# A change to a kernel

A Trainium2 kernel in Tile for eight cores. Each change is traced through the code before it is run; then its result is given, and at the end why.

## The inputs

From the reference program:

~~~python
kernel_name = 'mk_prb_d1_jaxref_r8_792660'
~~~

The reference program's inputs, by name, type and shape, before any split over the cores:

~~~text
L0_attn_resid: bfloat16 [4, 1024, 256]
L0_attn_norm_w: bfloat16 [256]
L0_attn_skip_w: bfloat16 [512, 256]
L0_attn_in_w: bfloat16 [512, 256]
L0_attn_conv_w: bfloat16 [512, 4]
L0_attn_conv_b: bfloat16 [512]
L0_attn_wd1: bfloat16 [128, 512]
L0_attn_wd2: bfloat16 [512, 128]
L0_attn_wd2_b: bfloat16 [512]
L0_attn_wB: bfloat16 [16, 512]
L0_attn_wC: bfloat16 [16, 512]
L0_attn_A_log: bfloat16 [512, 16]
L0_attn_W_D: bfloat16 [512]
L0_attn_out_w: bfloat16 [256, 512]
L0_ffn_Wr: bfloat16 [256, 8]
L0_ffn_W1: bfloat16 [8, 256, 512]
L0_ffn_V1: bfloat16 [8, 256, 512]
L0_ffn_W2: bfloat16 [8, 512, 256]
~~~

## The kernel

This version passes the check below. Lines that stand in the diff are not repeated here, as marked.

~~~python
import concourse.bass as bass
import concourse.tile as tile
from concourse import mybir
from concourse.libnrt import PhysicalAddress, get_dma_mask_from_physical, logical_to_physical_core_id
F32 = mybir.dt.float32
BF16 = mybir.dt.bfloat16
U32 = mybir.dt.uint32
ACT = mybir.ActivationFunctionType
ALU = mybir.AluOpType
AX = mybir.AxisListType
ET = mybir.EngineType
L = 1024
D = 256
E = 512
EH = 256
N = 16
NE = 8
FF = 512
EPS = 1e-5
CHUNKS = [(0, 256), (256, 512), (768, 256)]
NCH = len(CHUNKS)
NG = 4
def input_shard_spec():
    return {
        "L0_attn_resid": (("core_a", "core_b"), None, None),
        "L0_attn_skip_w": ("hbm", None),
        "L0_attn_wd2": ("hbm", None),
        "L0_attn_wd2_b": ("hbm",),
        "L0_attn_A_log": ("hbm", None),
        "L0_attn_W_D": ("hbm",),
    }
def kernel(tc, ins, outs):
    from contextlib import ExitStack
    with ExitStack() as st:
        _body(tc, ins, outs, st)
def _body(tc, ins, outs, st):
    nc = tc.nc
    out = outs[0]
    x_in = ins["L0_attn_resid"]
    pid = nc.partition_id()
    j = pid % 2
    def pool(name, bufs=1):
        return st.enter_context(tc.sbuf_pool(name=name, bufs=bufs))
    def psum(name, bufs):
        return st.enter_context(tc.psum_pool(name=name, bufs=bufs))
    cp = pool("const")
# ... lines 47 to 52 stand in the diff
    dgp = pool("dgp", 5)
    dr = st.enter_context(tc.tile_pool(name="dram", bufs=1, space=bass.MemoryType.DRAM))
    ps_mm = psum("psmm", 2)
    ps_o = psum("pso", 2)
# ... lines 57 to 74 stand in the diff
    adma = nc.scalar.dma_start
    xa = ctile([128, 8, D], BF16, "xa")
    xv = x_in[0].rearrange("(i p) d -> p i d", p=128)
    inw = ctile([128, 4, D], BF16, "inw")
    nw = ctile([128, 2], BF16, "nw")
    cw = ctile([128, 4, 4], BF16, "cw")
    alog = ctile([128, 2, N], BF16, "alog")
    cb = ctile([128, 4], BF16, "cb")
    wd1 = ctile([128, E], BF16, "wd1")
    wbc = ctile([32, E], BF16, "wbc")
    wd2 = ctile([128, 2, 128], BF16, "wd2")
    wd2b = ctile([128, 2], BF16, "wd2b")
    skw = ctile([128, 2, D], BF16, "skw")
    wD = ctile([128, 2], BF16, "wD")
    xo = ctile([128, 4, D], BF16, "xo")
    wr = ctile([128, 2, NE], BF16, "wr")
    outw = ctile([128, 2, E], BF16, "outw")
    dma(out=xa[:, 0:2, :], in_=xv[:, 0:2, :])
    adma(out=inw[:], in_=ins["L0_attn_in_w"].rearrange("(i p) d -> p i d", p=128))
    dma(out=nw[:], in_=ins["L0_attn_norm_w"].rearrange("(k p) -> p k", p=128))
    adma(out=cw[:], in_=ins["L0_attn_conv_w"].rearrange("(i p) k -> p i k", p=128))
    dma(out=xa[:, 2:8, :], in_=xv[:, 2:8, :])
    adma(out=wd1[:], in_=ins["L0_attn_wd1"][:, :])
    for c, (t0, n) in enumerate(CHUNKS):
        k = n // 256
        i0 = t0 // 256
        dma(out=xo[:, i0:i0 + k, :],
            in_=x_in[0, bass.ds(j * (n // 2) + t0, n // 2), :].rearrange("(i p) d -> p i d", p=128))
    dma(out=cb[:], in_=ins["L0_attn_conv_b"].rearrange("(i p) -> p i", p=128))
    dma(out=wbc[0:16, :], in_=ins["L0_attn_wB"][:, :])
    dma(out=wbc[16:32, :], in_=ins["L0_attn_wC"][:, :])
    dma(out=wd2[:], in_=ins["L0_attn_wd2"].rearrange("(i p) r -> p i r", p=128))
    dma(out=wd2b[:], in_=ins["L0_attn_wd2_b"].rearrange("(i p) -> p i", p=128))
    dma(out=alog[:], in_=ins["L0_attn_A_log"].rearrange("(i p) n -> p i n", p=128))
    dma(out=skw[:], in_=ins["L0_attn_skip_w"].rearrange("(i p) d -> p i d", p=128))
    dma(out=wD[:], in_=ins["L0_attn_W_D"].rearrange("(i p) -> p i", p=128))
    dma(out=wr[:], in_=ins["L0_ffn_Wr"].rearrange("(k p) e -> p k e", p=128))
    dma(out=outw[:], in_=ins["L0_attn_out_w"].rearrange("(i p) e -> p i e", p=128))
    irep = ctile([128, 128, NG], BF16, "irep")
    nc.gpsimd.memset(irep[:], 1.0)
    nc.gpsimd.affine_select(out=irep[:], in_=irep[:], compare_op=ALU.is_equal, fill=0.0,
                            base=0, pattern=[[-1, 128], [0, NG]], channel_multiplier=1)
    ones = ctile([128, 128], BF16, "ones")
    nc.vector.memset(ones[:], 1.0)
    zero = ctile([128, 512], BF16, "zero")
    nc.vector.memset(zero[:], 0.0)
    epsb = ctile([128, 1], F32, "epsb")
    nc.vector.memset(epsb[:], EPS)
    eps2b = ctile([128, 1], F32, "eps2b")
    nc.vector.memset(eps2b[:], EPS * EPS)
    iota8 = ctile([128, 4, 8], F32, "iota8")
    for e in range(8):
        nc.gpsimd.memset(iota8[:, :, e:e + 1], float(e))
    xin = ctile([128, 4, 3 + L], BF16, "xin")
    nc.gpsimd.memset(xin[:, :, 0:3], 0.0)
    def mm512():
        return ps_mm.tile([128, 512], F32, name="mm", tag="mm")
    def mmb():
        return ps_mm.tile([128, 1024], BF16, name="mmb", tag="mm")
    pw = ps_y.tile([128, 512], F32, name="pw", tag="py")
    for _ in range(10):
        nc.tensor.matmul(pw[:], lhsT=zero[:, 0:128], rhs=zero[:], start=True, stop=True)
    negA = ctile([128, 2, N], F32, "negA")
    def prep_negA():
        nc.scalar.activation(negA[:], alog[:], ACT.Exp)
        nc.vector.tensor_scalar(negA[:], negA[:], -1.0, None, op0=ALU.mult)
    mva = ctile([128, 8, 2], F32, "mva")
    s12 = ctile([128, 8], F32, "s12")
    rnT = ctile([128, 2, L], BF16, "rnT")
    rn = xa
    def stats(mv, xt, i):
        stt = sm.tile([128, nc.vector.BN_STATS_DIM], F32, name=f"bnst{i % 2}")
        nc.vector.bn_stats(stt[:], xt[:, i, :])
        nc.vector.bn_aggr(mv[:, i, :], stt[:])
    def front_ln_a(b0, b1):
        for i in range(b0, b1):
# ... lines 151 to 167 stand in the diff
    nc.vector.tensor_copy(cwf[:], cw[:])
    cbf = ctile([128, 4], F32, "cbf")
    wd2bf = ctile([128, 2], F32, "wd2bf")
    wDf = ctile([128, 2], F32, "wDf")
    inwT = ctile([128, 2, E], BF16, "inwT")
    skwT = ctile([128, 2, EH], BF16, "skwT")
    dcw = ctile([128, 4, 4, 128], BF16, "dcw")
    wd1T = ctile([128, 4, 128], BF16, "wd1T")
    wbcT = ctile([128, 4, 32], BF16, "wbcT")
    wd2T = ctile([128, EH], BF16, "wd2T")
    dwD = ctile([128, 2, 128], BF16, "dwD")
    def prep_inw():
        for kk in range(2):
            pt = mmb()
            for i in range(4):
                nc.tensor.transpose(pt[:, i * 128:(i + 1) * 128], inw[:, i, kk * 128:(kk + 1) * 128], ident[:])
            nc.scalar.activation(inwT[:, kk, :], pt[:, 0:512], ACT.Copy, scale=nwf[:, kk:kk + 1])
# ... lines 185 to 191 stand in the diff
        for i in range(4):
            nc.tensor.transpose(pt[:, i * 128:(i + 1) * 128], wd1[:, i * 128:(i + 1) * 128], ident[:])
            nc.tensor.transpose(pt[:, 512 + i * 32:512 + (i + 1) * 32], wbc[:, i * 128:(i + 1) * 128], ident[0:32, 0:32])
        nc.scalar.copy(wd1T[:].rearrange("p i r -> p (i r)"), pt[:, 0:512])
        nc.scalar.copy(wbcT[:].rearrange("p i r -> p (i r)"), pt[:, 512:640])
        pt = mmb()
        for i in range(2):
            nc.tensor.transpose(pt[:, i * 128:(i + 1) * 128], wd2[:, i, :], ident[:])
        for kk in range(2):
            for i in range(2):
                nc.tensor.transpose(pt[:, 256 + (2 * kk + i) * 128:256 + (2 * kk + i + 1) * 128],
                                    skw[:, i, kk * 128:(kk + 1) * 128], ident[:])
        nc.scalar.copy(wd2T[:], pt[:, 0:256])
        for kk in range(2):
            nc.scalar.activation(skwT[:, kk, :], pt[:, 256 + kk * 256:512 + kk * 256], ACT.Copy, scale=nwf[:, kk:kk + 1])
        nc.vector.tensor_copy(wd2bf[:], wd2b[:])
        nc.vector.tensor_copy(wDf[:], wD[:])
        for i in range(2):
            nc.vector.tensor_scalar(dwD[:, i, :], ident[:], wDf[:, i:i + 1], None, op0=ALU.mult)
    carry = ctile([128, N, 2], F32, "carry")
    cdram = dr.tile([N, L], BF16, name="cdram")
    class Front:
        pass
    ft = {}
    def ftile(c, shape, dt, name):
        key = (name, c % 2)
        if key not in ft:
            ft[key] = pool(f"ft_{name}{c % 2}")
        return ft[key].tile(shape, dt, name=f"{name}{c % 2}")
    def front_steps(c):
        t0, n = CHUNKS[c]
        nb = n // 128
        fr = Front()
        fr.c = c
        steps = []
        def alloc():
            fr.xc = ftile(c, [128, 4, n], BF16, "xc")
            fr.g = ftile(c, [128, 2, n], BF16, "g")
            fr.r = ftile(c, [128, n], BF16, "r")
            fr.dl = ftile(c, [128, 2, n], F32, "dl")
            fr.ct = ftile(c, [16, n], BF16, "ct")
            fr.cbc = []
            fr.dg = []
            fr.bn = ftile(c, [128, nb, N], BF16, "bn")
            fr.u = ftile(c, [128, 2, n], BF16, "u")
            fr.uT = ftile(c, [128, nb, EH], BF16, "uT")
        def inproj(i):
            if i == 0:
                alloc()
            p = mm512()
# ... lines 242 to 248 stand in the diff
                nc.tensor.matmul(p[:, 0:n], lhsT=dcw[:, i, k, :], rhs=xin[:, i, t0 + k:t0 + k + n],
                                 start=k == 0, stop=k == 3)
            nc.scalar.activation(fr.xc[:, i, :], p[:, 0:n], ACT.Silu, bias=cbf[:, i:i + 1])
        def skip(i):
            p = mm512()
            for kk in range(2):
                nc.tensor.matmul(p[:, 0:n], lhsT=skwT[:, kk, i * 128:(i + 1) * 128], rhs=rnT[:, kk, t0:t0 + n],
                                 start=kk == 0, stop=kk == 1)
            nc.scalar.activation(fr.g[:, i, :], p[:, 0:n], ACT.Silu)
        def rproj():
            p = mm512()
            for i in range(4):
                nc.tensor.matmul(p[:, 0:n], lhsT=wd1T[:, i, :], rhs=fr.xc[:, i, :], start=i == 0, stop=i == 3)
            nc.vector.tensor_copy(fr.r[:], p[:, 0:n])
        def cproj():
            p = mm512()
            for i in range(4):
                nc.tensor.matmul(p[0:16, 0:n], lhsT=wbcT[:, i, 16:32], rhs=fr.xc[:, i, :], start=i == 0, stop=i == 3)
            nc.vector.tensor_copy(fr.ct[:], p[0:16, 0:n])
            dma(out=cdram[:, t0:t0 + n], in_=fr.ct[:])
            for k in range(N // NG):
                t = cbp.tile([128, NG, n], BF16, name="cbc")
                dma(out=t[:], in_=cdram[k * NG:(k + 1) * NG, t0:t0 + n].unsqueeze(0).to_broadcast([128, NG, n]))
                fr.cbc.append(t)
        def bproj():
            p = mm512()
            for b in range(nb):
                for i in range(4):
# ... lines 277 to 287 stand in the diff
            shp = [128, nb, 128, NG]
            nc.vector.tensor_tensor(t[:], irep[:].unsqueeze(1).to_broadcast(shp),
                                    fr.bn[:, :, k * NG:(k + 1) * NG].unsqueeze(2).to_broadcast(shp), op=ALU.mult)
            fr.dg.append(t)
        def utr():
            pt = mmb()
            for b in range(nb):
# ... lines 295 to 305 stand in the diff
    class Scan:
        def __init__(self, fr):
            self.fr = fr
# ... lines 309 to 314 stand in the diff
            n = CHUNKS[self.fr.c][1]
            while self.next_exp <= min(upto, N - 1):
                p = self.next_exp
                for i in range(2):
                    da = dap.tile([128, 512], F32, name="da")
# ... lines 320 to 347 stand in the diff
            while self.acc_done <= min(upto, N - 1):
                p = self.acc_done
                if p == 0:
                    for i in range(2):
                        self.py.append(ps_y.tile([128, 512], F32, name="py", tag="py"))
                        nc.tensor.matmul(self.py[i][:, 0:n], lhsT=dwD[:, i, :],
                                         rhs=fr.xc[:, bass.ds(j * 2 + i, 1), :].rearrange("p a t -> p (a t)"), start=True, stop=False)
                q = self.qs.pop(p)
                for i in range(2):
                    nc.tensor.matmul(self.py[i][:, 0:n], lhsT=ident[:], rhs=q[:, i, :], start=False, stop=p == N - 1)
                if p == N - 1:
                    for i in range(2):
                        nc.vector.tensor_tensor(y2s[fr.c][:, :, i, :], self.py[i][:, 0:n].rearrange("p (h t) -> p h t", h=2),
                                                fr.g[:, i, :].rearrange("p (h t) -> p h t", h=2), op=ALU.mult)
                self.acc_done += 1
    xnT = ctile([128, 2, 512], BF16, "xnT")
    res = ctile([128, 4, D], F32, "res")
    cmbc = ctile([128, NE, 512], BF16, "cmbc")
    mvo = ctile([128, 4, 2], F32, "mvo")
    s1o = ctile([128, 4], F32, "s1o")
    def moe_ln():
        for i in range(4):
# ... lines 370 to 376 stand in the diff
        mv, s1 = mvo, s1o
        a1 = sm.tile([128, 4], F32, name="a1")
        b1 = sm.tile([128, 4], F32, name="b1")
        nc.vector.tensor_scalar(a1[:], s1[:], 1.0, None, op0=ALU.add)
        nc.vector.tensor_mul(b1[:], mv[:, :, 0], s1[:])
# ... lines 382 to 388 stand in the diff
        pt = mmb()
        for kk in range(2):
# ... lines 391 to 397 stand in the diff
                nc.tensor.transpose(pt[:, kk * 512 + i * 128:kk * 512 + (i + 1) * 128],
                                    xn[:, i, kk * 128:(kk + 1) * 128], ident[:])
        nc.scalar.copy(xnT[:].rearrange("p k t -> p (k t)"), pt[:])
    def moe_prep_b():
        mv, s1 = mvo, s1o
        p = mm512()
        for kk in range(2):
            nc.tensor.matmul(p[:, 32:40], lhsT=ones[:], rhs=wr[:, kk, :], start=kk == 0, stop=kk == 1)
        for i in range(4):
            for kk in range(2):
                nc.tensor.matmul(p[:, i * 8:(i + 1) * 8], lhsT=xrT[:, kk, i * 128:(i + 1) * 128], rhs=wr[:, kk, :],
                                 start=kk == 0, stop=kk == 1)
        pc = sm.tile([128, 5, NE], F32, name="pc")
        nc.vector.tensor_copy(pc[:].rearrange("p a e -> p (a e)"), p[:, 0:40])
        bc = [128, 4, NE]
        t = sm.tile(bc, F32, name="lgt")
        nc.vector.tensor_tensor(t[:], pc[:, 4:5, :].to_broadcast(bc), mv[:, :, 0:1].to_broadcast(bc), op=ALU.mult)
        nc.vector.tensor_sub(t[:], pc[:, 0:4, :], t[:])
        nc.vector.tensor_tensor(lg[:], t[:], s1[:].unsqueeze(2).to_broadcast(bc), op=ALU.mult)
        mx = sm.tile([128, 4], F32, name="mx")
        nc.vector.reduce_max(mx[:], lg[:], axis=AX.X)
        nc.vector.tensor_sub(lg[:], lg[:], mx[:].unsqueeze(2).to_broadcast(bc))
        nc.scalar.activation(ex[:], lg[:], ACT.Exp)
    def moe_prep_c():
        ng = sm.tile([128, 4, NE], F32, name="ng")
        nc.vector.tensor_scalar(ng[:], ex[:], -1.0, None, op0=ALU.mult)
        idx = sm.tile([128, 4, 8], U32, name="idx")
        m8 = sm.tile([128, 4, 8], F32, name="m8")
        for i in range(4):
            nc.vector.max(m8[:, i, :], ng[:, i, :])
            nc.vector.max_index(idx[:, i, :], m8[:, i, :], ng[:, i, :])
        idf = sm.tile([128, 4, 8], F32, name="idf")
        nc.vector.tensor_copy(idf[:], idx[:])
        ka = sm.tile([128, 4, NE], F32, name="ka")
        kb = sm.tile([128, 4, NE], F32, name="kb")
        nc.vector.tensor_tensor(ka[:], iota8[:], idf[:, :, 0:1].to_broadcast([128, 4, NE]), op=ALU.is_equal)
        nc.vector.tensor_tensor(kb[:], iota8[:], idf[:, :, 1:2].to_broadcast([128, 4, NE]), op=ALU.is_equal)
        nc.vector.tensor_add(ka[:], ka[:], kb[:])
        nc.vector.tensor_mul(ka[:], ka[:], ex[:])
        sums = sm.tile([128, 4], F32, name="sums")
        nc.vector.reduce_sum(sums[:], ka[:], axis=AX.X)
        nc.vector.reciprocal(sums[:], sums[:])
        comb = sm.tile([128, 4, NE], BF16, name="comb")
        nc.vector.tensor_tensor(comb[:], ka[:], sums[:].unsqueeze(2).to_broadcast([128, 4, NE]), op=ALU.mult)
        pt = mmb()
        for i in range(4):
            nc.tensor.transpose(pt[0:8, i * 128:(i + 1) * 128], comb[:, i, :], ident[:])
        cmT = sm.tile([8, 512], BF16, name="cmT")
        nc.vector.tensor_copy(cmT[:], pt[0:8, 0:512])
        cmd = dr.tile([8, 512], BF16, name="cmd")
        dma(out=cmd[:], in_=cmT[:])
        dma(out=cmbc[:], in_=cmd[:].unsqueeze(0).to_broadcast([128, NE, 512]))
    pos = []
    class Expert:
        def __init__(self, e):
            self.e = e
        def load(self):
            e = self.e
            self.w1 = wep.tile([128, 2, FF], BF16, name="w1")
            self.v1 = wep.tile([128, 2, FF], BF16, name="v1")
            self.w2 = wep.tile([128, 4, D], BF16, name="w2")
            dma(out=self.w1[:], in_=ins["L0_ffn_W1"][e].rearrange("(k p) f -> p k f", p=128))
            dma(out=self.v1[:], in_=ins["L0_ffn_V1"][e].rearrange("(k p) f -> p k f", p=128))
            dma(out=self.w2[:], in_=ins["L0_ffn_W2"][e].rearrange("(k p) d -> p k d", p=128))
        def scale(self):
            self.xs = mp.tile([128, 2, 512], BF16, name="xs")
# ... lines 464 to 479 stand in the diff
                pos.append(ps_o.tile([128, 2, D], F32, name="po"))
                nc.tensor.matmul(pos[hh][:].rearrange("p t d -> p (t d)"), lhsT=zero[:, 0:128], rhs=zero[:], start=True, stop=False)
            for f in range(4):
                nc.tensor.matmul(pos[hh][:, t, :], lhsT=self.hid[:, f, (2 * hh + t) * 128:(2 * hh + t + 1) * 128],
                                 rhs=self.w2[:, f, :], start=False, stop=False, skip_group_check=True)
            if e == NE - 1 and t == 1:
# ... lines 486 to 492 stand in the diff
    def outw_prep():
        pt = mmb()
        for i in range(4):
            for dd in range(2):
# ... lines 497 to 518 stand in the diff
        pa = PhysicalAddress.from_phys(ph)
        return pa.pnc, arm.pa.rid, get_dma_mask_from_physical(int(arm) % 128, ph)
    def exchange_y(c):
        for arm in tc.SwitchCoreId([ET.Pool], n=256):
            me = arm.logical % 8
            pnc, rid, mask = place(arm, me ^ 1)
            cc.remote_dma(yrecv[c][:], y2s[c][:, 1 - me % 2, :, :], remote_sem=cc.sems[c], pid=pnc, routing_id=rid,
# ... lines 526 to 620 stand in the diff
~~~

## The check

Each version is built for the chip and then run in the instruction-level simulator with its race detector on. The run must end, and the outputs must be finite and agree with the reference within bounds. A version can fail by a data race, a semaphore race, a deadlock, NaN or inf, wrong values, a read of memory that it has not written, or a refusal by the build. The simulator fills memory that was never written with NaN and refuses most reads of bytes that still belong to an earlier tile. Tile gives a tile its slot at its first write; tiles of one tag take their slots in the order in which the code first writes them, while other ready work may be reordered; a deadlock over slots is found when the kernel is built. The race detector takes semaphore waits and drains, with what follows from them, as order. Queue order serves between TensorE's matmuls and transposes, except in the row-tile case below; on another engine it does not order a compute instruction's write after an earlier compute instruction's read, whatever the distance. It also counts as data races, when nothing orders them, two engines on one PSUM bank and 32-partition quadrant, reads included; two matmuls from different row tiles of one tiling mode into one bank and quadrant; and two Pool instructions in which different Q7 cores both read or both write the same 16 partitions, the cores being counted from each operand's start partition. A wait on an engine's compute instruction covers its earlier compute instructions. Most reads of SBUF or PSUM bytes last written under another tensor's name are refused, padding included.

## Change 1, to the kernel above

~~~diff
--- before.py
+++ after.py
@@ -47,6 +47,7 @@
     sm = pool("small", 1)
     dap = pool("dap", 10)
     hp = pool("hp", 3)
+    hpp = pool("hpp", 4)
     mp = pool("moe", 2)
     wep = pool("wep", 2)
     cbp = pool("cbp", 5)
@@ -57,18 +58,19 @@
     ps_b = psum("psb", 2)
     ps_y = psum("psy", 2)
     yrecv = [cp.tile([128, 2, n // 2], BF16, name=f"yrecv{c}") for c, (t0, n) in enumerate(CHUNKS)]
-    gath = [cp.tile([128, 8, 3, D], BF16, name="gath0"), cp.tile([128, 8, 1, D], BF16, name="gath1")]
-    for t in gath:
-        nc.vector.memset(t[:], 0.0)
+    gath = [cp.tile([128, 8, n // 256, D], BF16, name=f"gath{c}") for c, (t0, n) in enumerate(CHUNKS)]
     ident = cp.tile([128, 128], BF16, name="ident")
     nc.gpsimd.memset(ident[:], 1.0)
     nc.gpsimd.affine_select(out=ident[:], in_=ident[:], compare_op=ALU.is_equal, fill=0.0,
                             base=0, pattern=[[-1, 128]], channel_multiplier=1)
+    nc.vector.memset(gath[0][:], 0.0)
+    nc.gpsimd.memset(gath[1][:], 0.0)
+    nc.vector.memset(gath[2][:], 0.0)
     cc = st.enter_context(tc.collective(
         replica_groups=[list(range(8))],
         shared_outs=[t[:] for t in yrecv] + [t[:] for t in gath],
-        sems=NCH + 2))
-    st.enter_context(tc.manual_schedule(engines={ET.PE, ET.Activation}))
+        sems=2 * NCH))
+    st.enter_context(tc.manual_schedule(engines={ET.PE, ET.Activation, ET.DVE}))
     def ctile(shape, dt, name):
         return cp.tile(shape, dt, name=name)
     dma = nc.sync.dma_start
@@ -151,17 +153,22 @@
             stats(mva, xa, i)
         nc.scalar.activation(s12[:, b0:b1], mva[:, b0:b1, 1], ACT.Sqrt, bias=eps2b[:], scale=1.0 + EPS)
         nc.vector.reciprocal(s12[:, b0:b1], s12[:, b0:b1])
+    def front_rn(b0, b1):
+        for i in range(b0, b1):
+            (nc.vector if b0 == 0 else nc.gpsimd).tensor_scalar(rn[:, i, :], xa[:, i, :], mva[:, i, 0:1], s12[:, i:i + 1],
+                                    op0=ALU.subtract, op1=ALU.mult)
     def front_ln_b(b0, b1):
-        for i in range(b0, b1):
-            nc.vector.tensor_scalar(rn[:, i, :], xa[:, i, :], mva[:, i, 0:1], s12[:, i:i + 1],
-                                    op0=ALU.subtract, op1=ALU.mult)
         pt = mmb()
         w = (b1 - b0) * 128
         for kk in range(2):
             for i in range(b0, b1):
                 o = kk * w + (i - b0) * 128
                 nc.tensor.transpose(pt[:, o:o + 128], rn[:, i, kk * 128:(kk + 1) * 128], ident[:])
-        nc.vector.tensor_copy(rnT[:, :, b0 * 128:b1 * 128], pt[:, 0:2 * w].rearrange("p (k t) -> p k t", k=2))
+        src = pt[:, 0:2 * w].rearrange("p (k t) -> p k t", k=2)
+        if b0 == 0:
+            nc.vector.tensor_copy(rnT[:, :, b0 * 128:b1 * 128], src)
+        else:
+            nc.scalar.copy(rnT[:, :, b0 * 128:b1 * 128], src)
     nwf = ctile([128, 2], F32, "nwf")
     nc.vector.tensor_copy(nwf[:], nw[:])
     cwf = ctile([128, 4, 4], F32, "cwf")
@@ -185,7 +192,7 @@
     def prep_dcw():
         for i in range(4):
             for k in range(4):
-                nc.vector.tensor_scalar(dcw[:, i, k, :], ident[:], cwf[:, i, k:k + 1], None, op0=ALU.mult)
+                nc.gpsimd.tensor_scalar(dcw[:, i, k, :], ident[:], cwf[:, i, k:k + 1], None, op0=ALU.mult)
     def prep_rest():
         nc.vector.tensor_copy(cbf[:], cb[:])
         pt = mmb()
@@ -242,7 +249,10 @@
             for kk in range(2):
                 nc.tensor.matmul(p[:, 0:n], lhsT=inwT[:, kk, i * 128:(i + 1) * 128], rhs=rnT[:, kk, t0:t0 + n],
                                  start=kk == 0, stop=kk == 1)
-            nc.scalar.copy(xin[:, i, 3 + t0:3 + t0 + n], p[:, 0:n])
+            if c == 0 and i % 2 == 0:
+                nc.vector.tensor_copy(xin[:, i, 3 + t0:3 + t0 + n], p[:, 0:n])
+            else:
+                nc.scalar.copy(xin[:, i, 3 + t0:3 + t0 + n], p[:, 0:n])
         def conv(i):
             p = mm512()
             for k in range(4):
@@ -277,11 +287,12 @@
                     nc.tensor.matmul(p[:, b * 16:(b + 1) * 16], lhsT=fr.xc[:, i, b * 128:(b + 1) * 128],
                                      rhs=wbcT[:, i, 0:16], start=i == 0, stop=i == 3)
             nc.vector.tensor_copy(fr.bn[:].rearrange("p b n -> p (b n)"), p[:, 0:nb * 16])
-        def delta():
+        def delta(i):
+            p = mm512()
+            nc.tensor.matmul(p[:, 0:n], lhsT=wd2T[:, i * 128:(i + 1) * 128], rhs=fr.r[:], start=True, stop=True)
+            nc.scalar.activation(fr.dl[:, i, :], p[:, 0:n], ACT.Softplus, bias=wd2bf[:, i:i + 1])
+        def umul():
             for i in range(2):
-                p = mm512()
-                nc.tensor.matmul(p[:, 0:n], lhsT=wd2T[:, i * 128:(i + 1) * 128], rhs=fr.r[:], start=True, stop=True)
-                nc.scalar.activation(fr.dl[:, i, :], p[:, 0:n], ACT.Softplus, bias=wd2bf[:, i:i + 1])
                 nc.vector.tensor_mul(fr.u[:, i, :], fr.dl[:, i, :], fr.xc[:, bass.ds(j * 2 + i, 1), :].rearrange("p a t -> p (a t)"))
         def mkdg(k):
             t = dgp.tile([128, nb, 128, NG], BF16, name="dg")
@@ -295,11 +306,13 @@
                 for i in range(2):
                     nc.tensor.transpose(pt[:, b * 256 + i * 128:b * 256 + (i + 1) * 128],
                                         fr.u[:, i, b * 128:(b + 1) * 128], ident[:])
-            nc.vector.tensor_copy(fr.uT[:].rearrange("p b e -> p (b e)"), pt[:, 0:nb * 256])
+            if c == 0:
+                nc.vector.tensor_copy(fr.uT[:].rearrange("p b e -> p (b e)"), pt[:, 0:nb * 256])
+            else:
+                nc.scalar.copy(fr.uT[:].rearrange("p b e -> p (b e)"), pt[:, 0:nb * 256])
         pre = [lambda i=i: inproj(i) for i in range(4)]
         silu = [lambda i=i: conv(i) for i in range(4)] + [lambda: skip(0), lambda: skip(1)]
-        post = [rproj, bproj, cproj, delta]
-        post += [lambda: mkdg(0), utr]
+        post = [rproj, lambda: delta(0), lambda: delta(1), cproj, bproj, lambda: mkdg(0), umul, utr]
         fr.mkdg = mkdg
         return fr, pre, silu, post
     y2s = [ctile([128, 2, 2, n // 2], BF16, f"y2_{c}") for c, (t0, n) in enumerate(CHUNKS)]
@@ -309,6 +322,7 @@
             self.das = {}
             self.next_exp = 0
             self.qs = {}
+            self.pbs = {}
             self.acc_done = 0
             self.py = []
         def exps(self, upto):
@@ -320,28 +334,36 @@
                     nc.scalar.activation(da[:, 0:n], self.fr.dl[:, i, :], ACT.Exp, scale=negA[:, i, p:p + 1])
                     self.das[p, i] = da
                 self.next_exp += 1
-        def pair(self, p):
+        def dbx(self, k):
+            if k in self.pbs or k >= 2 * N:
+                return
+            fr = self.fr
+            n = CHUNKS[fr.c][1]
+            p, i = k // 2, k % 2
+            pb = ps_b.tile([128, 512], F32, name="pb")
+            for b in range(n // 128):
+                nc.tensor.matmul(pb[:, b * 128:(b + 1) * 128], lhsT=fr.uT[:, b, i * 128:(i + 1) * 128],
+                                 rhs=fr.dg[p // NG][:, b, :, p % NG], start=True, stop=True)
+            self.pbs[k] = pb
+        def scan(self, k):
             fr = self.fr
             c = fr.c
             n = CHUNKS[c][1]
-            nb = n // 128
-            self.exps(p)
-            if p % NG == 1 and p // NG + 1 < N // NG:
-                fr.mkdg(p // NG + 1)
-            h = hp.tile([128, 2, n], BF16, name="h")
-            q = hp.tile([128, 2, n], BF16, name="q")
-            for i in range(2):
-                pb = ps_b.tile([128, 512], F32, name="pb")
-                for b in range(nb):
-                    nc.tensor.matmul(pb[:, b * 128:(b + 1) * 128], lhsT=fr.uT[:, b, i * 128:(i + 1) * 128],
-                                     rhs=fr.dg[p // NG][:, b, :, p % NG], start=True, stop=True)
-                da = self.das.pop((p, i))
-                nc.vector.tensor_tensor_scan(h[:, i, :], da[:, 0:n], pb[:, 0:n],
-                                             0.0 if c == 0 else carry[:, p, i:i + 1], ALU.mult, ALU.add)
-            if c < NCH - 1:
-                nc.vector.tensor_copy(carry[:, p, :], h[:, :, n - 1])
-            nc.gpsimd.tensor_tensor(q[:], h[:], fr.cbc[p // NG][:, p % NG:p % NG + 1, :].to_broadcast([128, 2, n]), op=ALU.mult)
-            self.qs[p] = q
+            p, i = k // 2, k % 2
+            if i == 0:
+                self.h = hpp.tile([128, 2, n], BF16, name="h")
+            da = self.das.pop((p, i))
+            nc.vector.tensor_tensor_scan(self.h[:, i, :], da[:, 0:n], self.pbs[k][:, 0:n],
+                                         0.0 if c == 0 else carry[:, p, i:i + 1], ALU.mult, ALU.add)
+            if i == 1:
+                if p % NG == 1 and p // NG + 1 < N // NG:
+                    fr.mkdg(p // NG + 1)
+                h = self.h
+                q = hp.tile([128, 2, n], BF16, name="q")
+                nc.gpsimd.tensor_tensor(q[:], h[:], fr.cbc[p // NG][:, p % NG:p % NG + 1, :].to_broadcast([128, 2, n]), op=ALU.mult)
+                if c < NCH - 1:
+                    nc.gpsimd.tensor_copy(carry[:, p, :], h[:, :, n - 1])
+                self.qs[p] = q
         def accum(self, upto):
             fr = self.fr
             n = CHUNKS[fr.c][1]
@@ -370,7 +392,7 @@
             stats(mvo, xo, i)
         nc.scalar.activation(s1o[:], mvo[:, :, 1], ACT.Sqrt, bias=epsb[:])
         nc.vector.reciprocal(s1o[:], s1o[:])
-    xrT = ctile([128, 2, 512], BF16, "xrT")
+    xrT = inw[:].rearrange("p (k i) d -> p k (i d)", k=2)
     lg = ctile([128, 4, NE], F32, "lg")
     ex = ctile([128, 4, NE], F32, "ex")
     def moe_prep_a():
@@ -382,7 +404,7 @@
         nc.vector.tensor_scalar(b1[:], b1[:], -1.0, None, op0=ALU.mult)
         xn = ctile([128, 4, D], BF16, "xn")
         for i in range(4):
-            nc.vector.tensor_scalar(xn[:, i, :], xo[:, i, :], mv[:, i, 0:1], s1[:, i:i + 1],
+            nc.gpsimd.tensor_scalar(xn[:, i, :], xo[:, i, :], mv[:, i, 0:1], s1[:, i:i + 1],
                                     op0=ALU.subtract, op1=ALU.mult)
             nc.gpsimd.tensor_scalar(res[:, i, :], xo[:, i, :], a1[:, i:i + 1], b1[:, i:i + 1],
                                     op0=ALU.mult, op1=ALU.add)
@@ -391,7 +413,7 @@
             for i in range(4):
                 nc.tensor.transpose(pt[:, kk * 512 + i * 128:kk * 512 + (i + 1) * 128],
                                     xo[:, i, kk * 128:(kk + 1) * 128], ident[:])
-        nc.scalar.copy(xrT[:].rearrange("p k t -> p (k t)"), pt[:])
+        nc.scalar.copy(xrT, pt[:].rearrange("p (k t) -> p k t", k=2))
         pt = mmb()
         for kk in range(2):
             for i in range(4):
@@ -464,16 +486,17 @@
             self.hid = mp.tile([128, 4, 512], BF16, name="hid")
             for kk in range(2):
                 nc.gpsimd.tensor_tensor(self.xs[:, kk, :], xnT[:, kk, :], cmbc[:, self.e, :], op=ALU.mult)
-        def hv(self, f):
+        def up(self, f):
             p = mm512()
             for kk in range(2):
                 nc.tensor.matmul(p[:], lhsT=self.w1[:, kk, f * 128:(f + 1) * 128], rhs=xnT[:, kk, :], start=kk == 0, stop=kk == 1)
-            sl = mp.tile([128, 512], BF16, name="sl")
-            nc.scalar.activation(sl[:], p[:], ACT.Silu)
+            self.sl = mp.tile([128, 512], BF16, name="sl")
+            nc.scalar.activation(self.sl[:], p[:], ACT.Silu)
+        def gate(self, f):
             p2 = mm512()
             for kk in range(2):
                 nc.tensor.matmul(p2[:], lhsT=self.v1[:, kk, f * 128:(f + 1) * 128], rhs=self.xs[:, kk, :], start=kk == 0, stop=kk == 1)
-            nc.vector.tensor_tensor(self.hid[:, f, :], p2[:], sl[:], op=ALU.mult)
+            nc.vector.tensor_tensor(self.hid[:, f, :], p2[:], self.sl[:], op=ALU.mult)
         def down(self, hh, t):
             e = self.e
             if e == 0 and t == 0:
@@ -486,7 +509,7 @@
                 nc.tensor.matmul(pos[hh][:].rearrange("p t d -> p (t d)"), lhsT=zero[:, 0:128], rhs=zero[:], start=False, stop=True)
                 nc.vector.tensor_add(res[:, 2 * hh:2 * hh + 2, :], pos[hh][:], res[:, 2 * hh:2 * hh + 2, :])
         def hv_steps(self):
-            return [lambda f=f: self.hv(f) for f in range(4)]
+            return [(lambda f=f: self.up(f), lambda f=f: self.gate(f)) for f in range(4)]
         def down_steps(self):
             return [lambda hh=hh, t=t: self.down(hh, t) for hh in range(2) for t in range(2)]
     outwT = ctile([128, 4, D], BF16, "outwT")
@@ -497,22 +520,18 @@
                 nc.tensor.transpose(pt[:, i * 256 + dd * 128:i * 256 + (dd + 1) * 128],
                                     outw[:, dd, i * 128:(i + 1) * 128], ident[:])
         nc.scalar.copy(outwT[:].rearrange("p i d -> p (i d)"), pt[:])
-    fins = [ctile([128, 3, D], BF16, "fin0"), ctile([128, 1, D], BF16, "fin1")]
-    def final(c):
+    fins = [ctile([128, n // 256, D], BF16, f"fin{c}") for c, (t0, n) in enumerate(CHUNKS)]
+    def final(c, t):
         t0, n = CHUNKS[c]
-        nt = n // 256
-        for t in range(nt):
-            p = mm512()
-            for i in range(2):
-                nc.tensor.matmul(p[:, 0:D], lhsT=y2s[c][:, bass.ds(j, 1), i, t * 128:(t + 1) * 128].rearrange("p a t -> p (a t)"),
-                                 rhs=outwT[:, bass.ds(j * 2 + i, 1), :].rearrange("p a d -> p (a d)"), start=i == 0, stop=False)
-            for i in range(2):
-                nc.tensor.matmul(p[:, 0:D], lhsT=yrecv[c][:, i, t * 128:(t + 1) * 128],
-                                 rhs=outwT[:, bass.ds(j * -2 + (2 + i), 1), :].rearrange("p a d -> p (a d)"),
-                                 start=False, stop=i == 1)
-            k = t0 // 256 + t
-            dst = fins[0][:, k, :] if c < NCH - 1 else fins[1][:, t, :]
-            nc.vector.tensor_add(dst, p[:, 0:D], res[:, k, :])
+        p = mm512()
+        for i in range(2):
+            nc.tensor.matmul(p[:, 0:D], lhsT=y2s[c][:, bass.ds(j, 1), i, t * 128:(t + 1) * 128].rearrange("p a t -> p (a t)"),
+                             rhs=outwT[:, bass.ds(j * 2 + i, 1), :].rearrange("p a d -> p (a d)"), start=i == 0, stop=False)
+        for i in range(2):
+            nc.tensor.matmul(p[:, 0:D], lhsT=yrecv[c][:, i, t * 128:(t + 1) * 128],
+                             rhs=outwT[:, bass.ds(j * -2 + (2 + i), 1), :].rearrange("p a d -> p (a d)"),
+                             start=False, stop=i == 1)
+        nc.vector.tensor_add(fins[c][:, t, :], p[:, 0:D], res[:, t0 // 256 + t, :])
     def place(arm, r):
         base = arm.logical - arm.logical % 8
         ph = logical_to_physical_core_id(base + r, arm.node_id_4, trn_type="TRN2")
@@ -526,95 +545,99 @@
                           dma_engine_mask=mask)
     def recv_y(c):
         cc.wait_inc(cc.sems[c], 16, acquire=[yrecv[c][:]])
-    def send_final(k):
+    def send_final(cs):
         for arm in tc.SwitchCoreId([ET.Pool], n=256):
             me = arm.logical % 8
             pnc, rid, mask = place(arm, 0)
-            cc.remote_dma(gath[k][:, me, :, :], fins[k][:], remote_sem=cc.sems[NCH + k], pid=pnc, routing_id=rid,
-                          dma_engine_mask=mask)
+            tot = sum(bin(get_dma_mask_from_physical(
+                logical_to_physical_core_id(arm.logical - me + r, arm.node_id_4, trn_type="TRN2"), int(arm) % 128)).count("1")
+                for r in range(8))
+            for c in cs:
+                cc.remote_dma(gath[c][:, me, :, :], fins[c][:], remote_sem=cc.sems[NCH + c], pid=pnc, routing_id=rid,
+                              dma_engine_mask=mask)
             if me == 0:
-                tot = sum(bin(get_dma_mask_from_physical(
-                    logical_to_physical_core_id(arm.logical + r, arm.node_id_4, trn_type="TRN2"), int(arm) % 128)).count("1")
-                    for r in range(8))
-                cc.wait_inc(cc.sems[NCH + k], tot, acquire=[gath[k][:]])
-        for b in range(4):
-            for c, (t0, n) in enumerate(CHUNKS):
-                if (c == NCH - 1) != (k == 1):
-                    continue
-                m = n // 2
-                nt = m // 128
-                i0 = t0 // 256 if k == 0 else 0
-                for jj in range(2):
-                    eng = dma if (b + jj) % 2 == 0 else adma
-                    eng(out=out[b, t0 + jj * m:t0 + (jj + 1) * m, :].rearrange("(i p) d -> p i d", p=128),
-                        in_=gath[k][:, 2 * b + jj, i0:i0 + nt, :])
+                for c in cs:
+                    cc.wait_inc(cc.sems[NCH + c], tot, acquire=[gath[c][:]])
+        for c in cs:
+            t0, n = CHUNKS[c]
+            for b in range(4):
+                (dma if b % 2 == 0 else adma)(
+                    out=out[b, t0:t0 + n, :].rearrange("(i p) d -> p i d", p=128),
+                    in_=gath[c][:, 2 * b:2 * b + 2, :, :].rearrange("p r i d -> p (r i) d"))
     def emit(steps):
         for s in steps:
             s()
-    def weave(sc, pairs, steps, lag=3):
-        pairs = list(pairs)
+    def weave(sc, lo, hi, units, lag=2, lead=None, last=None):
         k = 0
-        for a, p in enumerate(pairs):
-            sc.pair(p)
-            sc.accum(p - lag)
-            upto = (len(steps) * (a + 1)) // len(pairs)
-            while k < upto:
-                steps[k]()
-                k += 1
-    experts = [Expert(e) for e in range(NE)]
+        if lead is not None:
+            sc.exps(lead)
+        for s in range(lo, hi):
+            if lead is None:
+                sc.exps(s // 2 + 2)
+            upto = (len(units) * (s + 1 - lo)) // (hi - lo)
+            mine = units[k:upto]
+            k = upto
+            for u in mine:
+                if isinstance(u, tuple):
+                    u[0]()
+            sc.dbx(s)
+            sc.dbx(s + 1)
+            sc.scan(s)
+            for u in mine:
+                if isinstance(u, tuple):
+                    u[1]()
+                else:
+                    u()
+            if s % 2 == 1:
+                sc.accum(s // 2 - lag)
+    ex_ = [Expert(e) for e in range(NE)]
     front_ln_a(0, 2)
     prep_inw()
+    front_rn(0, 2)
     front_ln_b(0, 2)
     prep_dcw()
     fr0, pre, silu, post = front_steps(0)
     emit(pre)
     front_ln_a(2, 8)
     moe_ln()
+    front_rn(2, 8)
     prep_rest()
     prep_negA()
     emit(silu[:4])
     emit(post)
-    experts[0].load()
-    experts[1].load()
+    ex_[0].load()
+    ex_[1].load()
     sc0 = Scan(fr0)
-    sc0.exps(1)
     fr1, pre1, silu1, post1 = front_steps(1)
-    sc0.exps(2)
-    weave(sc0, range(0, 8), [lambda: front_ln_b(2, 4), lambda: front_ln_b(4, 6)] + pre1 + [moe_prep_a, moe_prep_b, moe_prep_c])
-    sc0.exps(12)
-    weave(sc0, range(8, 13), silu[4:] + silu1 + [experts[0].scale] + post1[:3] + experts[0].hv_steps() + [post1[3]])
-    sc0.exps(15)
-    weave(sc0, range(13, 16), post1[4:] + [outw_prep])
+    weave(sc0, 0, 14, [lambda: front_ln_b(2, 4), lambda: front_ln_b(4, 6)] + pre1 + [moe_prep_a, moe_prep_b, moe_prep_c])
+    weave(sc0, 14, 26, silu[4:] + silu1 + post1[:3], lead=12)
+    weave(sc0, 26, 32, [ex_[0].scale] + post1[3:] + [outw_prep])
     sc1 = Scan(fr1)
-    sc1.exps(1)
     sc0.accum(15)
-    weave(sc1, range(0, 3), experts[0].down_steps() + [experts[1].scale, experts[2].load])
+    weave(sc1, 0, 2, [ex_[1].scale])
     exchange_y(0)
-    sc1.exps(6)
-    weave(sc1, range(3, 7), experts[1].hv_steps() + [experts[2].scale] + experts[2].hv_steps())
-    weave(sc1, range(7, 9), experts[1].down_steps() + [experts[3].load] + experts[2].down_steps() + [experts[4].load])
+    weave(sc1, 2, 10, ex_[0].hv_steps() + ex_[1].hv_steps(), lead=5)
+    weave(sc1, 10, 12, [ex_[2].load, ex_[2].scale] + ex_[0].down_steps() + [ex_[3].load, ex_[3].scale] + ex_[1].down_steps())
+    weave(sc1, 12, 20, ex_[2].hv_steps() + ex_[3].hv_steps(), lead=10)
+    fr2, pre2, silu2, post2 = front_steps(2)
+    weave(sc1, 20, 24, [ex_[4].load, ex_[4].scale] + ex_[2].down_steps() + [lambda: front_ln_b(6, 8)] + pre2
+          + [ex_[5].load, ex_[5].scale] + ex_[3].down_steps())
     recv_y(0)
-    sc1.exps(12)
-    weave(sc1, range(9, 13), [experts[3].scale] + experts[3].hv_steps() + [experts[4].scale] + experts[4].hv_steps())
-    fr2, pre2, silu2, post2 = front_steps(2)
-    weave(sc1, range(13, 14), [lambda: front_ln_b(6, 8)] + pre2 + experts[3].down_steps())
-    sc1.exps(15)
-    weave(sc1, range(14, 16), silu2 + experts[4].down_steps() + post2)
+    weave(sc1, 24, 32, silu2 + ex_[4].hv_steps() + post2[:3], lead=15)
+    emit(post2[3:])
     sc2 = Scan(fr2)
-    sc2.exps(1)
     sc1.accum(15)
-    weave(sc2, range(0, 2), [experts[5].load, experts[5].scale])
+    weave(sc2, 0, 4, ex_[4].down_steps() + [ex_[6].load, ex_[6].scale])
     exchange_y(1)
-    sc2.exps(6)
-    weave(sc2, range(2, 7), experts[5].hv_steps() + [experts[6].load, experts[6].scale] + experts[6].hv_steps())
+    weave(sc2, 4, 10, ex_[5].hv_steps() + ex_[6].hv_steps()[:2], lead=5)
+    weave(sc2, 10, 16, ex_[6].hv_steps()[2:] + [ex_[7].load, ex_[7].scale] + ex_[7].hv_steps(), lead=8)
     recv_y(1)
-    weave(sc2, range(7, 9), experts[5].down_steps() + [experts[7].load, experts[7].scale] + experts[6].down_steps())
-    sc2.exps(12)
-    weave(sc2, range(9, 13), experts[7].hv_steps() + experts[7].down_steps())
-    weave(sc2, range(13, 16), [lambda: final(0), lambda: final(1)])
+    weave(sc2, 16, 24, ex_[5].down_steps() + ex_[6].down_steps() + ex_[7].down_steps())
+    weave(sc2, 24, 28, [lambda: final(0, 0), lambda: final(1, 0), lambda: final(1, 1)])
+    send_final([0, 1])
+    weave(sc2, 28, 32, [])
     sc2.accum(15)
     exchange_y(2)
-    send_final(0)
     recv_y(2)
-    final(2)
-    send_final(1)
+    final(2, 0)
+    send_final([2])
~~~

### Trace

1. Diff, in order.
- Pools: new `hpp` with 4 slots for `h`; `hp` now serves only `q`. `mp = pool("moe", 2)` is an unchanged context line.
- `gath` becomes three tiles with 1, 2 and 1 row groups, and their memsets move. `sems` goes from 5 to 6. DVE joins PE and ACT in `manual_schedule`.
- `front_rn` is split out, on Pool for later blocks. `rnT`, `xin` and `uT` copies are divided between ACT and DVE. `dcw` scaling moves to Pool.
- `delta(i)` and `umul` replace `delta`; `post` has eight entries.
- `pair` becomes `dbx(k)` plus `scan(k)`, with `pbs`. The carry copy moves to Pool.
- `xrT` becomes a view of `inw`. `xn` moves to Pool.
- `hv` splits into `up` and `gate`, with `self.sl` between them.
- `final(c, t)`, `fins` and `send_final(cs)` are per chunk. `weave` is rewritten over half-steps; the driver is rescheduled.

2. Space. `gath` was 12288 + 4096 = 16384 bytes per partition and is now 4096 + 8192 + 4096 = 16384. `fins` stays at 2048. `h` gains one 2048-byte slot, and dropping the `xrT` tile gives 2048 back. The net change is zero.

3. `xrT` over `inw`: [128, 4, 256] viewed as [128, 2, 512]. Its only listed earlier readers are the `prep_inw` transposes. `moe_prep_a` writes it with `nc.scalar.copy(xrT, ...)` before `moe_prep_b` reads it. It keeps the name `inw`, so no foreign-name read arises.

4. Pool operands. `front_rn`, `dcw`, `xn` and the carry copy read and write SBUF only. The Trainium skill's PSUM page bars GpSimd from PSUM; the new copies out of PSUM are all on `nc.vector` or `nc.scalar`. Every one starts at partition 0, so each core stays on its own 16 partitions.

5. `ps_b`, two slots. At s, `dbx(s)` is normally already done and `dbx(s + 1)` needs the slot of pb(s-1), whose reader `scan(s-1)` is emitted before. At s=0 both slots are free; at s=31 `dbx(32)` returns. `dg` for group 1 is made in scan(3) and first needed by `dbx(8)` at s=7. No cycle here.

6. `dap`, ten slots. Before `lead=12`, the first weave ended at s=13 with `exps(8)`. At s=14, p=7..12 is 12 tiles. Does ACT block for ever on the eleventh? It waits for scan(14), then scan(15). Units at s=14: 11*1//12 = 0. pb(14) was made at s=13, and pb(15) needs only scan(13). Neither scan needs a later ACT instruction, so ACT resumes. The other leads hold at most five p's: sc1 lead=5 from p=1, lead=10 from p=6, lead=15 from p=12; sc2 lead=5 from p=2, lead=8 from p=5.

7. `q`, three slots: q(p) needs `accum(p-3)`, emitted one p earlier by `sc.accum(s // 2 - lag)` with lag 2. In order.

8. `self.sl` between `up` and `gate`. `weave` runs `u[0]()` for every tuple of a step, then the scan, then `u[1]()`. With two tuples of one expert in a step, is the first `sl` lost? In `weave(sc1, 24, 32, silu2 + ex_[4].hv_steps() + post2[:3], lead=15)` there are 6+4+3 = 13 units over 8 steps: upto = 1, 3, 4, 6, 8, 9, 11, 13. Step five takes units 6 and 7, both of `ex_[4]`: up(0), up(1), gate(0), gate(1). The second `up` rebinds `self.sl`, so gate(0) multiplies by block 1's silu. `hid[:, 0, :]` of expert 4 is wrong. A finite-value fault, if the kernel gets as far as running.

9. The `hid` slots. `scale` makes `self.hid` with name "hid" in `mp`, two slots. The first write is in `gate(0)`; the last read is in `down`. The order by expert:
- hid0, hid1 are written in sc1 2..10, read by downs in 10..12.
- hid2, hid3 are written in 12..20, read in 20..24.
- hid4 is written in sc1 24..32, read in sc2 0..4.
- hid5 and the first half of hid6 are written in sc2 4..10.
- hid6's rest and hid7 are written in sc2 10..16 by `ex_[6].hv_steps()[2:] + [ex_[7].load, ex_[7].scale] + ex_[7].hv_steps()`.
- `ex_[5].down_steps()` comes only in `weave(sc2, 16, 24, ...)`.
So hid7 needs hid5's slot before the matmuls that read hid5 are reached.

10. Can those matmuls run ahead? Eight units over six steps: upto = 1, 2, 4, 5, 6, 8. At s=13 the unit is expert 7's block 0. Its gate's DVE multiply is hid7's first write, and it waits for `ex_[5].down`. DVE is now in written order, so scan(14) waits behind it. pb(14) then keeps its slot; at s=15 `dbx(16)` needs that slot. PE is manual too, and `dbx(16)` precedes every `ex_[5].down` matmul. The loop is: gate(7,0) waits for the hid5 read on PE, which waits behind `dbx(16)`, which waits for scan(14), which waits behind gate(7,0).

11. Would DVE freedom break the loop? The `mm` tag gives a second one. gate(7,0) and gate(7,1) each hold one of two `ps_mm` slots until their DVE multiplies run; both write hid7. The next up(2) at s=15 needs a slot, on PE, still ahead of `ex_[5].down`. The cycle stands either way.

12. Related slots. `w2` of expert 7 also needs expert 5's `w2` slot, but that only delays a sync DMA, since `up` and `gate` of 7 use w1 and v1. xs7 needs xs5, whose gates were emitted by s=10. Only `hid` closes a loop. Step six of that same weave also pairs up(2) and up(3) of expert 7, the fault of step 8 again.

13. The tail. `send_final` waits on `sems[NCH + c]`, indices 3 to 5 of 6, each for one chunk with the summed `tot`; `final(c, t)` covers t=0; 0, 1; 0, matching n//256. Nothing earlier than the slot cycle comes from there.

14. Ranking. Two faults stand: the overwritten `self.sl` gives finite wrong values only at run time, whereas the three live `hid` tiles in two slots block PE and DVE against each other on every schedule and are met when slots are assigned at build. The forecast is a deadlock over slots.

Verdict before the run: it deadlocks (chance of passing: 2 in 100).

### Result

The version deadlocked.

~~~text
concourse.bass_interp.DeadlockException: Deadlock detected!
Tile w2_2572 (needed by I-2575, InstDMACopy from kernel.py::483) is waiting for a slot of tag 'w2' (without tag= or offset=, a tile's tag is its name) of pool 'wep' (bufs=2); all of that tag's slots are held by w2_1857, w2_2150.
Tile hid_2577 (needed by I-2594, InstTensorTensor from kernel.py::499) is waiting for a slot of tag 'hid' (without tag= or offset=, a tile's tag is its name) of pool 'moe' (bufs=2); all of that tag's slots are held by hid_1871, hid_2155.
Tile mm_2611 (needed by I-2612, InstMatmult from kernel.py::492) is waiting for a slot of tag 'mm' (without tag= or offset=, a tile's tag is its name) of pool 'psmm' (bufs=2); all of that tag's slots are held by mm_2591, mm_2607.
If the tiles on a line above must be live at the same time, raise bufs= for their tag or give some of them another tag.
Core 0, ins I-2606, InstTensorScalarPtr from kernel.py::356 deadlocked waiting for instruction I-2594, InstTensorTensor from kernel.py::499 to start in instruction I-2606
Core 0, ins I-2610, InstTensorTensor from kernel.py::499 deadlocked waiting for instruction I-2606, InstTensorScalarPtr from kernel.py::356 to start in instruction I-2610
Core 0, ins I-2613, InstMatmult from kernel.py::492 deadlocked waiting for instruction I-2612, InstMatmult from kernel.py::492 to start in instruction I-2613
Core 0, ins I-2615, InstActivation from kernel.py::494 deadlocked waiting for instruction I-2613, InstMatmult from kernel.py::492 to complete in instruction I-2615
Core 0, ins I-2617, InstMatmult from kernel.py::492 deadlocked waiting for instruction I-2612, InstMatmult from kernel.py::492 to start in instruction I-2617
Core 0, ins I-2620, InstActivation from kernel.py::494 deadlocked waiting for instruction I-2618, InstMatmult from kernel.py::492 to complete in instruction I-2620
Core 0, ins I-2620, InstActivation from kernel.py::494 deadlocked waiting for instruction 
~~~

## Trying a fix

Steps 9 to 11 found it: hid_2577, first written by I-2594, is expert 7's tile; hid_1871 and hid_2155 are experts 5 and 6. The repair must issue `ex_[5].down_steps()` before expert 7's blocks. Step 8's overwritten `self.sl` needs one entry per block.

~~~diff
--- before.py
+++ after.py
@@ -474,4 +474,5 @@
         def __init__(self, e):
             self.e = e
+            self.sl = {}
         def load(self):
             e = self.e
@@ -491,11 +492,11 @@
             for kk in range(2):
                 nc.tensor.matmul(p[:], lhsT=self.w1[:, kk, f * 128:(f + 1) * 128], rhs=xnT[:, kk, :], start=kk == 0, stop=kk == 1)
-            self.sl = mp.tile([128, 512], BF16, name="sl")
-            nc.scalar.activation(self.sl[:], p[:], ACT.Silu)
+            self.sl[f] = mp.tile([128, 512], BF16, name="sl")
+            nc.scalar.activation(self.sl[f][:], p[:], ACT.Silu)
         def gate(self, f):
             p2 = mm512()
             for kk in range(2):
                 nc.tensor.matmul(p2[:], lhsT=self.v1[:, kk, f * 128:(f + 1) * 128], rhs=self.xs[:, kk, :], start=kk == 0, stop=kk == 1)
-            nc.vector.tensor_tensor(self.hid[:, f, :], p2[:], self.sl[:], op=ALU.mult)
+            nc.vector.tensor_tensor(self.hid[:, f, :], p2[:], self.sl.pop(f)[:], op=ALU.mult)
         def down(self, hh, t):
             e = self.e
@@ -631,7 +632,7 @@
     exchange_y(1)
     weave(sc2, 4, 10, ex_[5].hv_steps() + ex_[6].hv_steps()[:2], lead=5)
-    weave(sc2, 10, 16, ex_[6].hv_steps()[2:] + [ex_[7].load, ex_[7].scale] + ex_[7].hv_steps(), lead=8)
+    weave(sc2, 10, 16, ex_[6].hv_steps()[2:] + ex_[5].down_steps() + [ex_[7].load, ex_[7].scale] + ex_[7].hv_steps(), lead=8)
     recv_y(1)
-    weave(sc2, 16, 24, ex_[5].down_steps() + ex_[6].down_steps() + ex_[7].down_steps())
+    weave(sc2, 16, 24, ex_[6].down_steps() + ex_[7].down_steps())
     weave(sc2, 24, 28, [lambda: final(0, 0), lambda: final(1, 0), lambda: final(1, 1)])
     send_final([0, 1])
~~~

Twelve units over six half-steps give two each: expert 5's downs fall at s=11 and s=12, expert 7's blocks at s=14 and s=15, so the `hid` and `w2` slots are released by PE work already issued. At most two blocks share a half-step, which two `sl` and two `mm` slots hold. No bytes are added. The remaining risk is a race or wrong value in the rescheduled part that the deadlock hid; nothing printed shows one. Chance of passing: 85 in 100.

The patched version passed the check.

The run confirms that the slot cycle is gone and that no other fault stopped the patched version, which was not run on a chip. The patch cures both faults; no run tested the `self.sl` hunks alone. The cause's "must issue" is too strong: the message also offers raising `bufs=`, untried here, with the space left unknown. No part of the change is given up; blocks share the half-steps s=10, 14 and 15 in pairs, of which only s=15 was a pair before the patch.

## Why change 1 failed

The rule comes from the message: a tile waits until a slot of its tag is free. The last reads of the tile that holds the slot therefore must not themselves stand, through the written order of PE and DVE or through another slot, behind the instructions that wait for it. Before the change `experts[5].down_steps()` stood before `experts[7].hv_steps()`, and this protected `hid`.

The second fault has its own rule, from Python: an attribute keeps only its last binding. Before the change `sl` was local to `hv(f)`, which made and read it in one call.

On a chip. The build stops while the instructions are being ordered, so no program exists and nothing reaches a chip.

The trace in hindsight. The forecast was right; steps 9 to 11 decided it. Step 10's loop through `dbx(16)`, which "precedes every" expert 5 `down` matmul, holds by the printed order, but the message names the `mm` block of step 11. Step 12's claim that the `w2` wait "only delays a sync DMA" fits: the message lists the slot, but no "deadlocked waiting" line in its printed part names that DMA, I-2575. Step 8's overwritten `self.sl` is real in the printed code, as is step 12's second pairing. The patched version keeps one `sl` per block, so both pairings are mended there. Step 13's "waits on" is loose: `cc.wait_inc` as called here declares the count and holds no engine itself, and later accesses of `gath[c]` wait for it; the forecast does not turn on this.

To carry over. When a change reorders steps under a manual schedule, count the live tiles of each tag against `bufs` in written order, and check that the last reader of the oldest does not wait, through an engine's written order or another slot, for the first write of the newest; writing that reader first is the plain way to get this. When it splits a step in two, check that what the first half hands over survives a second first half.
